# A change to a kernel

A Trainium2 kernel in raw Bass for eight cores. Each change is traced through the code before it is run; then its result is given, and at the end why.

## The inputs

From the reference program:

~~~python
kernel_name = 'mk_seq_postln_d2_jaxref_r8_3ec474'
~~~

The reference program's inputs, by name, type and shape, before any split over the cores:

~~~text
L0_attn_x: float32 [2, 1024, 128]
L0_attn_Wq: float32 [128, 128]
L0_attn_Wk: float32 [128, 128]
L0_attn_Wv: float32 [128, 128]
L0_attn_Wo: float32 [128, 128]
L0_attn_bo: float32 [128]
L0_ffn_q_w: float32 [128, 128]
L0_ffn_q_b: float32 [128]
L0_ffn_k_w: float32 [128, 64]
L0_ffn_k_b: float32 [64]
L0_ffn_v_w: float32 [128, 64]
L0_ffn_v_b: float32 [64]
L0_ffn_o_w: float32 [128, 128]
L0_ffn_o_b: float32 [128]
L0_ffn_router_w: float32 [128, 8]
L0_ffn_router_b: float32 [8]
L0_ffn_w1: float32 [8, 128, 256]
L0_ffn_b1: float32 [8, 256]
L0_ffn_w2: float32 [8, 256, 128]
L0_ffn_b2: float32 [8, 128]
L1_attn_Wq: float32 [16, 128, 64]
L1_attn_Wk: float32 [16, 128, 64]
L1_attn_Wv: float32 [16, 128, 64]
L1_attn_proj_w: float32 [128, 1024]
L1_attn_proj_b: float32 [128]
L1_ffn_gate_w: float32 [14, 128]
L1_ffn_w1: float32 [14, 128, 256]
L1_ffn_b1: float32 [14, 256]
L1_ffn_w2: float32 [14, 256, 128]
L1_ffn_b2: float32 [14, 128]
~~~

## The kernel

This version passes the check below. Parts that the changes do not touch are left out, as marked.

~~~python
from contextlib import ExitStack, contextmanager
import concourse.bass as bass
from concourse import mybir
F32 = mybir.dt.float32
F32R = mybir.dt.float32r
BF16 = mybir.dt.bfloat16
ALU = mybir.AluOpType
ACT = mybir.ActivationFunctionType
AX = mybir.AxisListType
P = 128
D = 128
B, S = 2, 1024
CORES = 8
SHARE = CORES // B
OWN = S // SHARE
OC = OWN // P
H = 16
BANK = 512
CB = BANK // P
CH = S // P
NB = S // BANK
G = 4
HG = H // G
HD = D // H
MROW = 0
ONE = HD
E0, E1 = 8, 14
F = 256
FC = F // P
HS = 64
XP = S // H
NP = OWN // XP
EPS = 1e-5
BIG = 1e30
class Phase:
    def __init__(self, nc, tag):
        self.nc, self.tag, self.buffers, self.semaphores = nc, tag, ExitStack(), []
    def sb(self, name, shape, dt=F32):
        return self.buffers.enter_context(self.nc.sbuf_tensor(f"{self.tag}_{name}", shape, dt))
    def sem(self, name):
        self.semaphores.append(self.nc.alloc_semaphore(name=f"{self.tag}_{name}"))
        return self.semaphores[-1]
    @contextmanager
    def block(self):
        with self.buffers:
            with self.nc.Block() as block:
                yield block
            self.nc.clear_and_free_semaphores(self.semaphores)
            self.nc.all_engine_barrier()
class Banks:
    def __init__(self, ph, tensors):
        self.full = [ph.sem(f"bank{i}_full") for i in range(len(tensors))]
        self.free = [ph.sem(f"bank{i}_free") for i in range(len(tensors))]
        self.tensors = tensors
    def place(self, n):
        return n % len(self.tensors), n // len(self.tensors)
    def claim(self, pe, place):
        b, i = place
        if i:
            pe.wait_ge(self.free[b], i)
        return self.tensors[b]
    def filled(self, eng, place):
        b, i = place
        eng.wait_ge(self.full[b], i + 1)
        return self.tensors[b]
    def read(self, eng, place):
        b, i = place
        eng.wait_ge(self.free[b], i + 1)
class Kept:
    def __init__(self, nc, stack):
        def sb(name, shape, dt=F32):
            return stack.enter_context(nc.sbuf_tensor(name, shape, dt))
# ... lines 73 to 84 left out
        self.s_out = nc.alloc_semaphore(name="output_stored")
        self.s_ex1 = nc.alloc_semaphore(name="second_experts_loaded")
        self.psum = stack.enter_context(nc.psum_tensor("psum", [P, 8, BANK], F32))
    def bank(self, i):
        return self.psum[:, i, :]
    def keep_warm(self, pe, times, cols=BANK, bank=7):
        for _ in range(times):
            pe.matmul(self.bank(bank)[:, 0:cols], self.maskq[:, 0:P], self.maskq[:, 0:cols], start=True, stop=True)
    def fill(self, pe, times, w):
        for _ in range(times):
            pe.matmul(w[:, 0:BANK], self.maskq[:, 0:P], self.maskq[:], start=True, stop=True)
    def load_table(self, act, function, i=0):
        act.activation(self.table[:, i:i + 1], self.ident[:, 0:1], function)
class HeadBuffers:
    def __init__(self, nc, stack, later):
        def sb(name, shape, dt=F32):
            return stack.enter_context(nc.sbuf_tensor(name, shape, dt))
# ... lines 102 to 105 left out
        self.hb = [sb(f"hb{i}", [P, 2]) for i in range(2)]
# ... lines 107 to 110 left out
        self.sums = sb("sums_sb", [P, HG])
        self.pack = sb("pack_sb", [P, 32])
# ... lines 113 to 123 left out
class Load:
    def __init__(self, K, hb, t):
        self.K, self.hb, self.t = K, hb, t
    def place(self, ph):
        self.mf = ph.sb("mask", [P, P])
        self.s_id, self.s_w, self.s_m, self.s_pick, self.s_zero, self.s_clear, self.s_small = (ph.sem(x) for x in (
            "identity", "weights", "masks", "rounded_constants", "zeros", "mask_cleared", "constants"))
        self.s_x = [ph.sem(f"x{n}") for n in range(NB)]
        self.s_t, self.s_xt = ph.sem("transposed"), ph.sem("transposes_out")
    def sync(self, sp):
        K, hb, t = self.K, self.hb, self.t
# ... lines 135 to 142 left out
        for dst, src in small:
            sp.dma_start(dst, src).then_inc(self.s_small, 16)
        sp.wait_ge(self.s_small, 16 * len(small))
    def gpsimd(self, pool):
        pool.memset(self.hb.v[:], 0.0).then_inc(self.s_zero, 1)
# ... lines 148 to 152 left out
        K, hb = self.K, self.hb
# ... lines 154 to 157 left out
        pool.tensor_copy(K.maskq[:, BANK - P:], self.mf[:])
        pool.wait_ge(self.s_pick, 16 * len(rounded))
    def vector(self, dve):
        K, hb = self.K, self.hb
        dve.memset(K.maskq[:], 0.0).then_inc(self.s_clear, 1)
        dve.memset(hb.mz[:].bitcast(F32), 0.0)
        dve.memset(hb.rr[:].bitcast(F32), 0.0)
        for n in range(NB):
            dve.wait_ge(self.s_t, n + 1)
            dve.tensor_copy(hb.XT[:, BANK * n:BANK * n + BANK], K.bank(6 + n)).then_inc(self.s_xt, 1)
    def tensor(self, pe):
        K, hb = self.K, self.hb
        pe.wait_ge(self.s_clear, 1)
        K.keep_warm(pe, 7, BANK - P)
        pe.wait_ge(self.s_id, 16)
        for n in range(NB):
            pe.wait_ge(self.s_x[n], 16)
            for c in range(CB):
                last = pe.transpose(K.bank(6 + n)[:, P * c:P * c + P], hb.X[:, CB * n + c, :], K.ident[:])
            last.then_inc(self.s_t, 1)
        pe.wait_ge(self.s_w, 48)
def project_phase(nc, K, hb, tag, layer, queries, load=None):
    ph = Phase(nc, tag)
    banks = Banks(ph, [K.bank(i) for i in range(6)])
    s_hi = ph.sem("hi_made")
    nq = queries.shape[1]
    width = min(BANK, nq)
# ... lines 185 to 189 left out
    weights, bias, vb = hb.hw[layer], hb.hb[layer], hb.vb[layer]
    rounded = [sum(kind < 2 for kind, _, _ in units[:n + 1]) for n in range(len(units))]
    with ph.block() as block:
        if load:
# ... lines 194 to 196 left out
        def _(pe):
            if load:
                load.tensor(pe)
            for n, (kind, a, cols) in enumerate(units):
                w = banks.claim(pe, banks.place(n))
                if load:
                    pe.wait_ge(load.s_xt, a // BANK + 1)
                if kind < 2:
                    last = pe.matmul(w[:, 0:cols], weights[:, kind, :], (queries if kind else hb.XT)[:, a:a + cols],
                                     start=True, stop=True)
                else:
# ... lines 208 to 212 left out
        def _(act):
            if load:
                act.wait_ge(load.s_clear, 1)
                act.activation(K.table[:, 0:1], K.maskq[:, 0:1], ACT.Identity)
                act.wait_ge(load.s_w, 48)
            for n, (kind, a, cols) in enumerate(units):
                if kind < 2:
                    w = banks.filled(act, banks.place(n))
                    act.activation(hb.hi[kind][:, a:a + cols], w[:, 0:cols], ACT.Identity,
                                   bias=bias[:, kind:kind + 1]).then_inc(s_hi, 1)
        @block.vector
        def _(dve):
            if load:
                load.vector(dve)
                dve.wait_ge(load.s_w, 48)
                dve.wait_ge(load.s_zero, 1)
            for n, (kind, a, cols) in enumerate(units):
                w = banks.filled(dve, banks.place(n))
                if kind < 2:
# ... lines 232 to 234 left out
                else:
                    c = a // P
                    last = dve.tensor_tensor(
                        hb.v[:, c:c + CB].rearrange("p c g (j r) -> p c (g j) r", r=32)[:, :, :, 0:HD],
                        w.rearrange("p (c h r) -> p c h r", c=CB, r=HD),
                        vb[:].rearrange("p (h r) -> p h r", r=HD).unsqueeze(1).broadcast_to([P, CB, H, HD]), ALU.add)
                last.then_inc(banks.free[n % 6], 1)
class Job:
    def __init__(self, g, q0, qw, causal):
        self.g, self.q0, self.qw, self.causal = g, q0, qw, causal
        self.chunks = range((q0 + qw) // P if causal else CH)
        self.halves = range(2 if self.chunks[-1] >= CB else 1)
        self.tiles = [(c, j, n) for c in self.chunks for n in (BANK // self.width(c),)
                      for j in range(0, HG, n)]
        self.maxima = [(c, x, j, n) for x in self.halves for c in range(qw // P)
                       for n in (BANK // self.keys(c, x),) for j in range(0, HG, n)]
    def first(self, c):
        return max(0, P * c - self.q0) if self.causal else 0
    def width(self, c):
        return self.qw - self.first(c)
    def at(self, c, i):
        w = self.width(c)
        return slice(i * w, i * w + w)
    def ends_diagonal(self, i):
        c, j, heads = self.tiles[i]
        return self.causal and P * c >= self.q0 and j + heads == HG
    def keys(self, c, x):
        return min(BANK, self.q0 + P * c + P - BANK * x) if self.causal else BANK
    def diagonal(self, c, x):
        return self.causal and BANK * x + self.keys(c, x) == self.q0 + P * c + P
def attention_steps(jobs, late):
    timed, made, last = [], set(), len(jobs) - 1
    lagging = []
    for n in range(last + 1):
        job, done = jobs[n], 0
        total = sum((HG + HG) * job.width(c) for c in job.chunks)
        for c in job.chunks:
            for i, (chunk, _, heads) in enumerate(job.tiles):
                if chunk == c:
                    timed.append((n + done / total, ("score", n, i)))
                    done += heads * job.width(c)
            lagging.append(("weigh", n, c))
            if len(lagging) > LAG:
                timed.append((n + done / total, lagging.pop(0)))
                done += HG * job.width(c)
                if n and c == LAG - 1:
                    timed.append((n + done / total, ("out", n - 1, 0)))
    timed += [(last + 1.1, weigh) for weigh in lagging] + [(last + 1.5, ("out", last, 0))]
    for n, job in enumerate(jobs):
        count = len(job.maxima)
        timed += [(n - 1 + MAX_FROM + (MAX_TO - MAX_FROM) * (i + 0.5) / count, ("max", n, i)) for i in range(count)]
        timed.append((n - 1 + TOP_AT, ("top", n, 0)))
        for x in job.halves:
            if (job.g, x) not in made:
                made.add((job.g, x))
                timed.append((n - 2 + KEYS_AT + 0.1 * x, ("keys", job.g, x)))
        timed.append((n - 2 + KEYS_AT + 0.25, ("queries", n, 0)))
        if n <= last - late:
            timed += [(n + 2 + RECIPROCAL_AT, ("reciprocal", n, 0)), (n + INVERSE_AT, ("inverse", n, 0))]
        else:
            timed += [(n + at, (kind, n, 0)) for kind, at in (("sums", 1.6), ("spread", 1.7), ("pack", 1.8))]
    return [s for _, s in sorted(timed, key=lambda x: x[0])]
MAX_FROM, MAX_TO, TOP_AT, KEYS_AT, RECIPROCAL_AT, INVERSE_AT = -0.3, 0.7, 0.8, 0.0, 0.1, 2.6
LAG = 2
WORK_STEPS = ("max", "top", "keys", "queries", "inverse", "sums", "spread", "pack")
WORK, TILES = 4, 3
RING, OUTPUTS = 3, 4
def attention_phase(nc, K, hb, tag, jobs, scale, late, ahead=(), clear=False):
    ph = Phase(nc, tag)
    kpad, qp, v, rr = hb.kpad, hb.qp, hb.v, hb.rr
    widest = max(job.qw for job in jobs)
    kc = [ph.sb(f"kc{i}", [P, BANK], F32R) for i in range(2)]
    pr = [ph.sb(f"pr{i}", [P, HG, widest]) for i in range(RING)]
    mx = ph.sb("mx", [P, 2, CB, 2, HG])
    oe = [ph.sb(f"oe{i}", [P, widest]) for i in range(OUTPUTS)]
    inv = [ph.sb(f"inv{i}", [P, widest]) for i in range(2)]
    ct = [ph.sb(f"ct{i}", [P, widest]) for i in range(2)]
    dn = ph.sb("dn", [P, 2, 16])
    rd = ph.sb("rd", [P, 16])
    inverses = [ph.sb(f"inverses{i}", [P, CB * HG]) for i in range(2)]
    rh = ph.sb("rh", [P, 2, 16], F32R)
    banks = Banks(ph, [K.bank(i) for i in range(WORK)])
    tiles = [K.bank(WORK + i) for i in range(TILES)]
    o_ps = K.bank(WORK + TILES)
    s_step = ph.sem("vector_step")
    s_mx = ph.sem("half_maxima")
    s_st, s_p, s_pv, s_oe = (ph.sem(x) for x in ("scores", "exp_done", "weighed", "outputs_read"))
    s_dn, s_rd, s_rr, s_ct = (ph.sem(x) for x in (
        "denominators_spread", "reciprocals", "reciprocals_back", "context"))
    s_ctc = [ph.sem(f"context_packed{i}") for i in range(2)]
    s_ahead = ph.sem("ahead")
    steps, last = attention_steps(jobs, late), len(jobs) - 1
    work = {s: banks.place(n) for n, s in enumerate(s for s in steps if s[0] in WORK_STEPS)}
    tile_no = {s[1:]: n for n, s in enumerate(s for s in steps if s[0] == "score")}
    chunk_no = {s[1:]: n for n, s in enumerate(s for s in steps if s[0] == "weigh")}
    keys_no = {s[1:]: n for n, s in enumerate(s for s in steps if s[0] == "keys")}
    s_kd = [ph.sem(f"keys_padded{i}") for i in range(len(keys_no))]
    DIRECT = len(jobs[0].halves)
    selected = {(s[1], jobs[s[1]].tiles[s[2]][0]): at for at, s in enumerate(
        s for s in steps if s[0] == "score" and jobs[s[1]].ends_diagonal(s[2]))}
    s_sel, s_clear = ph.sem("masked"), ph.sem("planes_cleared")
    chunk_tiles = {}
    for (n, i), at in tile_no.items():
        chunk_tiles[n, jobs[n].tiles[i][0]] = at + 1
    with ph.block() as block:
        @block.sync
        def _(sp):
            for kind, n, i in steps:
                if kind == "keys" and keys_no[n, i] >= DIRECT:
                    at, a = keys_no[n, i], slice(BANK * i, BANK * i + BANK)
                    banks.read(sp, work[kind, n, i])
                    if clear:
                        sp.wait_ge(s_clear, at - DIRECT + 1)
                    for j in range(HG):
                        r = slice(32 * j, 32 * j + 32)
                        sp.dma_start(kpad[r, n, j, a].bitcast(F32), kc[at % 2][r, :].bitcast(F32)).then_inc(s_kd[at], 16)
                if kind == "out" and n <= last - late:
                    qw = jobs[n].qw
                    sp.wait_ge(s_oe, n + 1)
                    sp.dma_start(dn[:, n % 2, 0:qw // 32],
                                 oe[n % OUTPUTS][ONE::32, 0:qw].rearrange("j (a f) -> j a f", a=32)).then_inc(s_dn, 16)
                if kind == "reciprocal":
                    qw = jobs[n].qw
                    sp.wait_ge(s_rd, n + 1)
                    if n:
                        banks.read(sp, work["inverse", n - 1, 0])
                    for part in range(2):
                        sp.dma_start(rr[ONE + part::32, 0:qw].bitcast(F32).rearrange("j (a f) -> j a f", a=32),
                                     rh[:, part, 0:qw // 32].bitcast(F32)).then_inc(s_rr, 16)
                if kind == "out" and n == 0:
                    for dst, src in ahead:
                        sp.dma_start(dst, src).then_inc(s_ahead, 16)
                if kind == "inverse":
                    job = jobs[n]
                    sp.wait_ge(s_ct, n + 1)
                    for j in range(HG):
                        sp.dma_start(hb.ctc[HD * (HG * job.g + j):HD * (HG * job.g + j + 1), job.q0:job.q0 + job.qw],
                                     ct[n % 2][32 * j:32 * j + HD, 0:job.qw]).then_inc(s_ctc[n % 2], 16)
            for i in range(2):
                sp.wait_ge(s_ctc[i], 16 * HG * len(jobs[i:last - late + 1:2]))
            if ahead:
                sp.wait_ge(s_ahead, 16 * len(ahead))
        @block.gpsimd
        def _(pool):
            zero = pool.to_reg(0.0)
            if clear:
                for g, x in [k for k in keys_no if keys_no[k] >= DIRECT]:
                    pool.memset(kpad[:, g, :, BANK * x:BANK * x + BANK].bitcast(F32), 0.0).then_inc(s_clear, 1)
            for s in steps:
                kind, n, i = s
                if kind == "score" and jobs[n].ends_diagonal(i):
                    c = jobs[n].tiles[i][0]
                    x = pr[chunk_no[n, c] % RING][:, :, jobs[n].first(c):jobs[n].first(c) + P]
                    pool.wait_ge(s_p, chunk_tiles[n, c])
                    pool.affine_select(x, x, [[0, HG], [1, P]], ALU.is_ge, zero, base=0,
                                       channel_multiplier=-1).then_inc(s_sel, 1)
                if kind == "inverse":
                    job = jobs[n]
                    banks.read(pool, work[s])
                    if n >= 2:
                        pool.wait_ge(s_ctc[n % 2], 16 * HG * (n // 2))
                    pool.tensor_tensor(ct[n % 2][:, 0:job.qw], oe[n % OUTPUTS][:, 0:job.qw], inv[n % 2][:, 0:job.qw],
                                       ALU.mult).then_inc(s_ct, 1)
        @block.scalar
        def _(act):
            K.load_table(act, ACT.Exp)
            for s in steps:
                kind, n, i = s
                if kind == "keys":
                    at = keys_no[n, i]
                    if at == 0:
# ... lines 406 to 411 left out
                    elif at >= DIRECT:
# ... lines 413 to 415 left out
                        act.activation(kc[at % 2][:], w, ACT.Identity,
                                       bias=hb.onerow[:, HG:]).then_inc(banks.free[work[s][0]], 1)
                if kind in ("queries", "top"):
                    job, w = jobs[n], banks.filled(act, work[s])
                    act.activation(qp[:, job.g, job.q0:job.q0 + job.qw], w[:, 0:job.qw], ACT.Copy)\
                       .then_inc(banks.free[work[s][0]], 1)
                if kind == "score":
                    job = jobs[n]
                    c, j, heads = job.tiles[i]
                    at, a, w = tile_no[n, i], job.first(c), job.width(c)
                    act.wait_ge(s_st, at + 1)
                    if chunk_no[n, c] >= RING:
# ... lines 428 to 431 left out
                if kind == "out":
                    act.wait_ge(s_pv, chunk_no[n, jobs[n].chunks[-1]] + 1)
                    if n >= OUTPUTS:
                        act.wait_ge(s_ct, n - OUTPUTS + 1)
                    act.activation(oe[n % OUTPUTS][:, 0:jobs[n].qw], o_ps[:, 0:jobs[n].qw], ACT.Copy).then_inc(s_oe, 1)
                if kind == "pack":
                    job, w = jobs[n], banks.filled(act, work[s])
                    r = slice(32 * job.g, 32 * job.g + 32)
                    act.activation(hb.ctc[r, job.q0:job.q0 + job.qw], w[r, 0:job.qw], ACT.Copy)\
                       .then_inc(banks.free[work[s][0]], 1)
                if kind == "inverse":
                    w = banks.filled(act, work[s])
                    if n >= 2:
                        act.wait_ge(s_ct, n - 1)
                    act.activation(inv[n % 2][:, 0:jobs[n].qw], w[:, 0:jobs[n].qw], ACT.Copy)\
                       .then_inc(banks.free[work[s][0]], 1)
        @block.vector
        def _(dve):
            for s in steps:
                kind, n, i = s
                if kind == "keys" and 0 < keys_no[n, i] < DIRECT:
                    w, at = banks.filled(dve, work[s]), keys_no[n, i]
                    for j in range(HG):
# ... lines 455 to 457 left out
                    dve.sem_inc(banks.free[work[s][0]], 1)
                if kind == "sums":
                    w, cols = banks.filled(dve, work[s]), HG * (jobs[n].qw // P)
                    dve.reciprocal(inverses[n % 2][:, 0:cols], w[:, 0:cols]).then_inc(banks.free[work[s][0]], 1)
                if kind == "spread":
                    w, qw = banks.filled(dve, work[s]), jobs[n].qw
                    if n - 2 > last - late:
                        banks.filled(dve, work["pack", n - 2, 0])
                    elif n >= 2:
                        dve.wait_ge(s_ctc[n % 2], 16 * HG * (n // 2))
                    dve.tensor_tensor(ct[n % 2][:, 0:qw], oe[n % OUTPUTS][:, 0:qw], w[:, 0:qw], ALU.mult)\
                       .then_inc(banks.free[work[s][0]], 1)
                if kind == "max":
                    job = jobs[n]
                    c, x, j, heads = job.maxima[i]
                    w, keys = banks.filled(dve, work[s]), job.keys(c, x)
                    mz = hb.mz[:, n % 2]
                    if n >= 2 and i == 0:
                        banks.filled(dve, work["top", n - 2, 0])
                    dst = mx[:, n % 2, c, x, j:j + heads] if len(job.halves) == 2 else \
                        mz[:, c, 32 * j + MROW:32 * (j + heads):32]
                    if job.diagonal(c, x):
                        for h in range(heads):
                            last_read = dve.tensor_tensor_reduce(
                                w[:, keys * h:keys * h + keys], w[:, keys * h:keys * h + keys], K.maskq[:, BANK - keys:], -1.0, BIG,
                                ALU.add, ALU.min, dst[:, h:h + 1])
                    else:
                        last_read = dve.reduce_max(dst, w[:, 0:heads * keys].rearrange("p (j k) -> p j k", j=heads),
                                                   AX.X, negate=True)
                    last_read.then_inc(banks.free[work[s][0]], 1)
                    if len(job.halves) == 2 and i == len(job.maxima) - 1:
                        for unit in range(max(0, i - WORK + 1), i + 1):
                            banks.read(dve, work["max", n, unit])
                        dve.tensor_tensor(mz[:, 0:job.qw // P, MROW::32], mx[:, n % 2, 0:job.qw // P, 0, :],
                                          mx[:, n % 2, 0:job.qw // P, 1, :], ALU.min).then_inc(s_mx, 1)
                if kind == "reciprocal":
                    f = jobs[n].qw // 32
                    dve.wait_ge(s_dn, 16 * (n + 1))
                    dve.reciprocal(rd[:, 0:f], dn[:, n % 2, 0:f]).then_inc(s_step, 1)
                    if n:
                        dve.wait_ge(s_rr, 32 * n)
                    dve.wait_ge(s_step, 2 * n + 1)
                    dve.tensor_copy(rh[:, 0, 0:f], rd[:, 0:f]).then_inc(s_step, 1)
                    dve.wait_ge(s_step, 2 * n + 2)
                    dve.tensor_tensor(rh[:, 1, 0:f], rd[:, 0:f], rh[:, 0, 0:f].bitcast(F32), ALU.subtract)\
                       .then_inc(s_rd, 1)
        @block.tensor
        def _(pe):
            pairs = 0
            for s in steps:
                kind, n, i = s
                if kind == "keys":
                    w = banks.claim(pe, work[s])
                    pe.matmul(w, hb.pick[:, 0, n], hb.hi[0][:, BANK * i:BANK * i + BANK], start=True, stop=False)
                    pe.matmul(w, hb.pick[:, 1, n], hb.lo[0][:, BANK * i:BANK * i + BANK], start=False,
                              stop=True).then_inc(banks.full[work[s][0]], 1)
                if kind in ("queries", "top"):
                    job, w = jobs[n], banks.claim(pe, work[s])
                    a = slice(job.q0, job.q0 + job.qw)
                    if kind == "top" and len(job.halves) == 2:
                        pairs += 1
                        pe.wait_ge(s_mx, pairs)
                    elif kind == "top":
                        for unit in range(max(0, len(job.maxima) - WORK), len(job.maxima)):
                            banks.read(pe, work["max", n, unit])
                    pe.matmul(w[:, 0:job.qw], hb.pick[:, 2, job.g], hb.hi[1][:, a], start=True, stop=False)
                    last_pass = pe.matmul(w[:, 0:job.qw], hb.pick[:, 3, job.g], hb.lo[1][:, a], start=False,
                                          stop=kind == "queries")
                    if kind == "top":
                        for c in range(job.qw // P):
                            last_pass = pe.matmul(w[:, P * c:P * c + P], hb.mz[:, n % 2, c, :], K.identr[:], start=False,
                                                  stop=c == job.qw // P - 1)
                    last_pass.then_inc(banks.full[work[s][0]], 1)
                if kind == "max":
                    job = jobs[n]
                    c, x, j, heads = job.maxima[i]
                    w, keys = banks.claim(pe, work[s]), job.keys(c, x)
                    if n + i == 0:
                        K.keep_warm(pe, 14 if clear else 5)
                    if i == 0:
                        banks.read(pe, work["queries", n, 0])
                        for y in job.halves:
                            pe.wait_ge(s_kd[keys_no[job.g, y]], HG if keys_no[job.g, y] < DIRECT else 16 * HG)
                    for h in range(heads):
                        q = job.q0 + P * c
                        last = pe.matmul(w[:, keys * h:keys * h + keys], qp[:, job.g, q:q + P],
                                         kpad[:, job.g, j + h, BANK * x:BANK * x + keys], start=True, stop=True)
                    last.then_inc(banks.full[work[s][0]], 1)
                if kind == "score":
                    job = jobs[n]
                    c, j, heads = job.tiles[i]
                    at, a, w = tile_no[n, i], job.first(c), job.width(c)
                    if i == 0:
                        banks.read(pe, work["top", n, 0])
                    if at >= TILES:
                        pe.wait_ge(s_p, at - TILES + 1)
                    for h in range(heads):
                        last = pe.matmul(tiles[at % TILES][:, job.at(c, h)], kpad[:, job.g, j + h, P * c:P * c + P],
                                         qp[:, job.g, job.q0 + a:job.q0 + job.qw], start=True, stop=True)
                    last.then_inc(s_st, 1)
                if kind == "weigh":
                    job, c = jobs[n], i
                    a = job.first(c)
# ... lines 561 to 593 left out
                if kind == "inverse":
                    w = banks.claim(pe, work[s])
                    pe.wait_ge(s_rr, 32 * (n + 1))
                    pe.matmul(w[:, 0:jobs[n].qw], hb.sel[:], rr[:, 0:jobs[n].qw], start=True,
                              stop=True).then_inc(banks.full[work[s][0]], 1)
WARM = 14
def norm_phase(nc, K, tag, X, XT, add, hb=None, out=None, split=False, router=None):
    ph = Phase(nc, tag)
    chunks = X.shape[1]
# ... lines 603 to 619 left out
    with ph.block() as block:
        @block.sync
        def _(sp):
            if out is not None:
                ov = out.rearrange("(c p) d -> p c d", p=P)
                for n in range(nb):
                    sp.wait_ge(s_x, n + 1)
                    sp.dma_start(ov[:, cb * n:cb * n + cb, :], X[:, cb * n:cb * n + cb, :]).then_inc(K.s_out, 16)
                sp.wait_ge(K.s_out, 16 * nb)
        @block.gpsimd
        def _(pool):
            for n in range(nb):
                xs = X[:, cb * n:cb * n + cb, :]
                other = xs if add == "moe" else K.acc[:] if add == "clip" else bias.unsqueeze(1).broadcast_to([P, cb, D])
                pool.tensor_tensor(z[:, n], xs, other, ALU.add).then_inc(s_z, 1)
        @block.scalar
        def _(act):
            def evacuate(n):
                w = banks.filled(act, banks.place(n))
                a = slice(cols * n, cols * n + cols)
                last = act.activation(XT[:, a], w[:, 0:cols], ACT.Copy)
                if split:
                    last.then_inc(s_xt, 1)
                    last = act.activation(K.xh[:, a], w[:, 0:cols], ACT.Copy)
                    last.then_inc(s_xh, 1)
                    act.wait_ge(s_xh, n + 1)
                    act.sem_inc(banks.free[n % 2], 1)
                else:
                    last.then_inc(banks.free[n % 2], 1)
# ... lines 649 to 660 left out
            if add == "context":
                w = banks.filled(act, banks.place(nb))
                act.activation(K.xto[:], w[:, 0:OWN], ACT.Copy).then_inc(banks.free[nb % 2], 1)
        @block.vector
        def _(dve):
            steps = [0]
            def then(ins):
                steps[0] += 1
                ins.then_inc(s_v, 1)
                dve.wait_ge(s_v, steps[0])
# ... lines 671 to 743 left out
def route_phase(nc, K, hb, tag, rw):
    ph = Phase(nc, tag)
    mt = ph.sb("mt", [D, OWN])
    s_y, s_mt, s_xh = ph.sem("projected"), ph.sem("mt"), ph.sem("rounded")
    w = K.bank(0)[:, 0:OWN]
    with ph.block() as block:
        @block.tensor
        def _(pe):
            pe.matmul(w, hb.hw[1][:, 3, :], hb.ctc[:, 0:OWN], start=True, stop=True).then_inc(s_y, 1)
            K.keep_warm(pe, 8)
            pe.wait_ge(s_mt, 1)
            for c in range(OC):
                pe.matmul(K.bank(6)[:, P * c:P * c + rw.shape[1]], mt[:, P * c:P * c + P], rw[:], start=True, stop=True)
        @block.scalar
        def _(act):
            act.wait_ge(s_y, 1)
            act.activation(mt[:], w, ACT.Identity, bias=hb.ob[:]).then_inc(s_mt, 1)
            act.activation(K.xh[:], w, ACT.Identity, bias=hb.ob[:]).then_inc(s_xh, 1)
        @block.vector
        def _(dve):
            dve.wait_ge(s_mt, 1)
            dve.wait_ge(s_xh, 1)
            dve.tensor_tensor(K.xl[:], mt[:], K.xh[:].bitcast(F32), ALU.subtract)
class Experts:
    def __init__(self, nc, stack, tag, experts):
        def sb(name, shape, dt=F32):
            return stack.enter_context(nc.sbuf_tensor(f"{tag}_{name}", shape, dt))
        self.n = experts
        self.w1 = sb("w1", [D, experts, F])
        self.w2 = sb("w2", [P, experts, FC, D])
        self.b1 = sb("b1", [P, experts, FC])
        self.b2 = sb("b2", [P, D])
    def split_buffers(self, nc, stack):
        self.w1h, self.w1l = (stack.enter_context(nc.sbuf_tensor(f"w1{x}_{self.n}", [D, self.n, F], F32R)) for x in "hl")
    def loads(self, t, n):
        loads = [(self.b1[:], t[f"b1_{n}"]), (self.b2[:], t[f"b2_{n}"])]
        for e in range(self.n):
            loads += [(self.w1[:, e, :], t[f"w1_{n}"][e]),
                      (self.w2[:, e], t[f"w2_{n}"][e].rearrange("(c p) d -> p c d", p=P))]
        return loads
def experts_phase(nc, K, ex, tag, weights, floor, plus, ahead=(), later=(), split=False):
    ph = Phase(nc, tag)
    E = ex.n
# ... lines 787 to 799 left out
    s_comb, s_ct, s_ctr, s_b, s_acc = (ph.sem(x) for x in ("combine", "combine_t", "combine_t_read", "bias", "added"))
    s_g, s_dn, s_wh = ph.sem("gelu"), ph.sem("down"), ph.sem("w1_rounded")
    s_ahead = ph.sem("ahead")
    DOWN = len(down_ps)
    def over(x):
        return x.unsqueeze(2).broadcast_to([P, OC, E])
    with ph.block() as block:
        @block.sync
        def _(sp):
            for dst, src in ahead:
                sp.dma_start(dst, src).then_inc(s_ahead, 16)
            for dst, src in later:
                sp.dma_start(dst, src).then_inc(K.s_ex1, 16)
            if ahead:
                sp.wait_ge(s_ahead, 16 * len(ahead))
        @block.gpsimd
        def _(pool):
            pool.memset(comb[:], 0.0).then_inc(s_comb, 1)
            for e in range(0 if split else E):
                pool.wait_ge(s_wh, e + 1)
                pool.tensor_tensor(ex.w1l[:, e, :], ex.w1[:, e, :], ex.w1h[:, e, :].bitcast(F32),
                                   ALU.subtract).then_inc(s_ws, 1)
        @block.scalar
        def _(act):
# ... lines 824 to 829 left out
            for e in range(E):
                w = up_banks.filled(act, up_banks.place(e))
                if e >= 2:
                    act.wait_ge(s_dn, e - 1)
                for f in range(FC):
                    last = act.activation(hid[e % 2][:, f, :], w[:, OWN * f:OWN * f + OWN], ACT.Gelu,
# ... lines 836 to 839 left out
                if e == 1:
                    act.wait_ge(s_ct, 1)
                    act.activation(combt[:], K.bank(7)[:, 0:OWN].rearrange("p (c t) -> p c t", c=OC),
                                   ACT.Copy).then_inc(s_ctr, 1)
        @block.vector
        def _(dve):
            steps = [0]
            def then(ins):
                steps[0] += 1
                ins.then_inc(s_v, 1)
                dve.wait_ge(s_v, steps[0])
# ... lines 851 to 877 left out
            for e in range(E):
                dve.wait_ge(s_dn, e + 1)
                for c in range(OC):
                    dve.wait_ge(s_acc, OC * e + c + 1)
# ... lines 882 to 884 left out
        def _(pe):
            def up(e):
                if not split:
                    pe.wait_ge(s_ws, e + 1)
                w = up_banks.claim(pe, up_banks.place(e))
                for f in range(FC):
                    a, r = slice(P * f, P * f + P), slice(OWN * f, OWN * f + OWN)
                    pe.matmul(w[:, r], ex.w1h[:, e, a], K.xh[:], start=True, stop=False)
                    pe.matmul(w[:, r], ex.w1h[:, e, a], K.xl[:], start=False, stop=False)
                    last = pe.matmul(w[:, r], ex.w1l[:, e, a], K.xh[:], start=False, stop=True)
                last.then_inc(up_banks.full[e % 3], 1)
            def down(e):
                up_banks.read(pe, up_banks.place(e))
                pe.wait_ge(s_g, (FC - 1) * (e + 1))
                if e >= DOWN:
                    pe.wait_ge(s_acc, OC * (e - DOWN + 2))
                for c in range(OC):
                    for f in range(FC):
                        last = pe.matmul(down_ps[e % DOWN][:, P * c:P * c + P], hid[e % 2][:, f, P * c:P * c + P],
                                         ex.w2[:, e, f, :], start=(f == 0), stop=(f == FC - 1))
                last.then_inc(s_dn, 1)
            up(0)
            up(1)
            for e in range(E):
                if e < E - 2:
                    up(e + 2)
                if e == min(2, E - 1):
                    pe.wait_ge(s_comb, 2)
                    for c in range(OC):
                        last = pe.transpose(K.bank(7)[:, P * c:P * c + P], comb[:, c, :], K.ident[:])
                    last.then_inc(s_ct, 1)
                    pe.wait_ge(s_ctr, 1)
                    for c in range(OC):
# ... lines 918 to 920 left out
class RowWeights:
    def __init__(self, nc, stack):
        def sb(name, shape):
            return stack.enter_context(nc.sbuf_tensor(name, shape, F32))
        self.wq = sb("wq", [D, H * HS])
        self.wk = sb("wk", [D, H * HS])
        self.wv = sb("wv", [D, H * HS])
        self.pw = sb("pw", [P, H // 2, D])
ROW_TILES = [(c, x) for c in range(CH) for x in (1, 0) if x or c < CB]
ROW_MAXIMA = [(c, x) for c in range(CH - 1, -1, -1) for x in (0, 1) if c >= CB or not x]
ROW_PROJECTIONS = [(kind, h) for kind in "qkv" for h in range(2)]
ROW_WORK, ROW_SCORES = 4, 2
ROW_WORK_STEPS = ("project", "max", "top", "denominators", "out")
def row_tile(c, x):
    return max(BANK * x, P * c), BANK * x + BANK
def row_steps():
    timed, lagging = [], []
    for n in range(NP):
        done, total = 0, sum(4 * (S - P * c) for c in range(CH))
# ... lines 940 to 958 left out
ROW_LAG = 2
ROW_MAX_FROM, ROW_MAX_TO, ROW_TOP_AT = 0.05, 0.95, (0.99, 0.85)
ROW_DENOMINATORS_AT = (1.05, 1.4), (0.93, 1.4)
def rows_phase(nc, K, rw, tag, scale, spare, ex, loaded):
    ph = Phase(nc, tag)
# ... lines 964 to 974 left out
    vd = [nc.dram_tensor(f"{tag}_values{i}", [P * H, HS], F32).ap() for i in range(OC)]
# ... lines 976 to 985 left out
    TILES, UNITS = len(ROW_TILES), len(ROW_MAXIMA)
    chunk_tiles = {c: i + 1 for i, (c, _) in enumerate(ROW_TILES)}
    def heads(x, rows, h, odd):
        return x[rows, :].rearrange("p (t i) -> p i t", i=H)[:, 8 * h + odd:8 * h + 8:2, :]
    with ph.block() as block:
# ... lines 991 to 1061 left out
        def _(dve):
            dve.wait_ge(s_const, 2)
            for s in steps:
# ... lines 1065 to 1075 left out
                if kind == "max":
# ... lines 1077 to 1088 left out
                    if (c, x) == (CB, 1):
                        banks.read(dve, work[s])
                        dve.tensor_tensor(mz[:, n % 2, CB:, HS], mx[:, n % 2, :, 0], mx[:, n % 2, :, 1],
                                          ALU.min).then_inc(s_mx, 1)
                if kind == "weigh" and i:
                    if i == 1:
# ... lines 1095 to 1099 left out
                if kind == "denominators":
# ... lines 1101 to 1103 left out
                    a = slice(BANK // 2 * i, BANK // 2 * i + BANK // 2)
                    dve.reciprocal(ri[:, a], w[:, 0:BANK // 2]).then_inc(banks.free[work[s][0]], 1)
                    if i:
                        for x in range(2):
# ... lines 1108 to 1114 left out
        def _(pe):
            for s in steps:
# ... lines 1117 to 1143 left out
                if kind == "top":
# ... lines 1145 to 1149 left out
                    else:
                        for unit in range(UNITS - ROW_WORK, UNITS):
                            banks.read(pe, work["max", n, unit])
                    for c in range(CB):
                        last = pe.matmul(w[:, P * c:P * c + P], mz[:, n % 2, CB * i + c, :], K.identr[:],
                                         start=True, stop=True)
                    last.then_inc(banks.full[work[s][0]], 1)
                if kind == "score":
                    c, x = ROW_TILES[i]
                    a, b = row_tile(c, x)
                    at, pair, s0 = TILES * n + i, n // 2, S * (n % 2)
                    if i < 2:
                        pe.wait_ge(s_kb, 16 * (pair + 1))
                        pe.wait_ge(s_one, pair + 1)
                        banks.read(pe, work["top", n, x])
                    if at >= ROW_SCORES:
                        pe.wait_ge(s_p, at - ROW_SCORES + 1)
                    w = tiles[at % ROW_SCORES]
                    pe.matmul(w[:, 0:b - a], ka[pair][:, s0 + P * c:s0 + P * c + P], qa[pair][:, s0 + a:s0 + b],
                              start=True, stop=False)
                    pe.matmul(w[:, 0:b - a], kb[pair][0:HS + 1, s0 + P * c:s0 + P * c + P],
                              qb[pair][0:HS + 1, s0 + a:s0 + b], start=False, stop=True).then_inc(s_st, 1)
                if kind == "weigh":
                    pe.wait_ge(s_sel, CH * n + i + 1)
                    if i == 0:
# ... lines 1175 to 1192 left out
                    last.then_inc(banks.full[work[s][0]], 1)
                if kind == "out":
                    w = banks.claim(pe, work[s])
                    if n == OC - 1:
                        K.keep_warm(pe, 12, bank=ROW_WORK)
                    pe.wait_ge(s_on, 2 * n + 2)
                    for e in range(H // 2):
                        for m in range(2):
                            last = pe.matmul(w[HS * m:HS * m + HS, 0:D], on[2 * n + m][:, e::H // 2], rw.pw[:, e, :],
                                             start=(e == 0), stop=(e == H // 2 - 1))
                    last.then_inc(banks.full[work[s][0]], 1)
def build(nc, t):
    with ExitStack() as stack:
        K = Kept(nc, stack)
        ex0 = Experts(nc, stack, "ex0", E0)
        layer0 = ExitStack()
        hb = HeadBuffers(nc, layer0, ex0)
        project_phase(nc, K, hb, "project0", 0, hb.XT, Load(K, hb, t))
        small = [(hb.hw[1][:], t["hw1"]), (hb.hb[1][:], t["hb1"]), (hb.vb[1][:], t["vb1"].partition_broadcast(P)),
                 (hb.bo[:], t["bo0"].partition_broadcast(P)), (hb.ob[:], t["ob1"]), (hb.own[:], t["own"]),
                 (K.pb[:], t["pb2"].partition_broadcast(P))]
        for i, (w, b, rank) in enumerate(K.router):
            small += [(w[:], t[f"rw{i}"]), (b[:], t[f"rb{i}"].partition_broadcast(P)), (rank[:], t[f"rank{i}"])]
        attention_phase(nc, K, hb, "attn0", [Job(g, q0, qw, True) for q0, qw, g in CAUSAL_ORDER], HD ** -0.5, 3, small,
                        clear=True)
        norm_phase(nc, K, "norm0", hb.X, hb.XT, "context", hb=hb)
        project_phase(nc, K, hb, "project1", 1, K.xto[:])
        attention_phase(nc, K, hb, "attn1", [Job(g, 0, OWN, False) for g in range(G)], (HD // 2) ** -0.5, 2,
                        ex0.loads(t, 0))
        route_phase(nc, K, hb, "route0", K.router[0][0])
        layer0.close()
        with ExitStack() as layer1:
            ex1 = Experts(nc, layer1, "ex1", E1)
            rw = RowWeights(nc, layer1)
            second = ex1.loads(t, 1)
            ex1.split_buffers(nc, layer1)
            with ExitStack() as moe0:
                ex0.split_buffers(nc, moe0)
                experts_phase(nc, K, ex0, "moe0", K.router[0], 0.0, 1e-8, later=second,
                              ahead=[(rw.wq[:], t["wq2"]), (rw.wk[:], t["wk2"]),
                                     (rw.wv[:], t["wv2"]), (rw.pw[:], t["pw2"])])
            norm_phase(nc, K, "norm1", K.xo, K.xto, "moe")
            rows_phase(nc, K, rw, "attn2", HS ** -0.5, ex0.w1, ex1, 16 * len(second))
            norm_phase(nc, K, "norm2", K.xo, K.xto, "rows", split=True, router=K.router[1][0])
            experts_phase(nc, K, ex1, "moe1", K.router[1], 1e-10, 0.0, split=True)
        norm_phase(nc, K, "norm3", K.xo, K.xto, "clip", out=t["out"])
CAUSAL_ORDER = [(0, BANK, 0)] + [(BANK, BANK, g) for g in range(G)] + [(0, BANK, g) for g in range(1, G)]
def kernel(**inputs):
    import numpy as np
    import concourse.bacc as bacc
    from concourse.bass_utils import run_bass_kernel_spmd
    a = {n: np.asarray(v) for n, v in inputs.items()}
    f32 = np.float32
    def head_columns(w, stride, hd):
        out = np.zeros(w.shape[:-1] + (H, HD), f32)
        out[..., :hd] = w.reshape(w.shape[:-1] + (H, stride))[..., :hd]
        return out.reshape(w.shape[:-1] + (H * HD,))
    def head_weights(wk, bk, wq, bq, wv, bv, wo, hd):
        return (np.stack([head_columns(wk, hd, hd), head_columns(wq, HD, hd), head_columns(wv, hd, hd),
                          head_columns(wo.T, hd, hd).T], axis=1),
                np.stack([head_columns(bk, hd, hd), head_columns(bq, HD, hd)], axis=1), head_columns(bv, hd, hd))
    zero = np.zeros(D, f32)
    rows = np.arange(P)
    later = rows[:, None] < rows[None, :]
    pick = np.zeros((P, 4, G, P), f32)
    for g in range(G):
        for j in range(HG):
            for r in range(HD):
                src, dst = HD * (HG * g + j) + r, 32 * j + r
                pick[src, 0, g, [dst + HD, dst + 3 * HD]] = 1.0
                pick[src, 1, g, dst + 2 * HD] = 1.0
                pick[src, 2, g, [dst + HD, dst + 2 * HD]] = 1.0
                pick[src, 3, g, dst + 3 * HD] = 1.0
    hw0, hb0, vb0 = head_weights(a["L0_attn_Wk"], zero, a["L0_attn_Wq"], zero, a["L0_attn_Wv"], zero, a["L0_attn_Wo"], HD)
    lat = D // 2
    hw1, hb1, vb1 = head_weights(a["L0_ffn_k_w"], a["L0_ffn_k_b"], a["L0_ffn_q_w"], a["L0_ffn_q_b"], a["L0_ffn_v_w"],
                                 a["L0_ffn_v_b"], a["L0_ffn_o_w"][:lat], HD // 2)
    wq, wk, wv = (a[f"L1_attn_W{x}"].transpose(1, 0, 2) for x in "qkv")
    arrays = {
# ... lines 1272 to 1275 left out
        "pick": pick,
        "sel": ((rows[:, None] // 32 == rows[None, :] // 32) & (rows[:, None] % 32 // 2 == ONE // 2)).astype(f32),
        "sums": ((rows[:, None] // 32 == np.arange(HG)) & (rows[:, None] % 32 == ONE)).astype(f32),
        "pack": ((rows[:, None] // 32 == np.arange(32) // HD) & (rows[:, None] % 32 == np.arange(32) % HD)).astype(f32),
        "hw0": hw0, "hb0": hb0, "vb0": vb0, "bo0": a["L0_attn_bo"],
        "hw1": hw1, "hb1": hb1, "vb1": vb1, "ob1": a["L0_ffn_o_b"].reshape(D, 1),
        "rw0": a["L0_ffn_router_w"],
        "rb0": a["L0_ffn_router_b"],
        "rank0": np.tile(np.arange(E0, 0, -1, dtype=f32), (P, 1)),
# ... lines 1285 to 1291 left out
        "rank1": np.tile(np.arange(E1, 0, -1, dtype=f32), (P, 1)),
    }
    for n, layer in enumerate(("L0_ffn", "L1_ffn")):
        experts = a[f"{layer}_b2"].shape[0]
        arrays[f"w1_{n}"] = a[f"{layer}_w1"]
# ... lines 1297 to 1299 left out
    each = [{"x": a["L0_attn_x"][i // SHARE], "own": np.tile(np.eye(SHARE, dtype=f32)[i % SHARE], (P, 1))}
            for i in range(CORES)]
    nc = bacc.Bacc("TRN2", target_bir_lowering=False, num_devices=1)
    feeds, tensors = [{} for _ in range(CORES)], {}
    for name in list(arrays) + ["x", "own"]:
# ... lines 1305 to 1307 left out
        tensors[name] = nc.dram_tensor(f"in_{name}", per_core[0].shape, mybir.dt.from_np(per_core[0].dtype),
                                       kind="ExternalInput").ap()
    tensors["out"] = nc.dram_tensor("out", (OWN, D), F32, kind="ExternalOutput").ap()
    build(nc, tensors)
    result = run_bass_kernel_spmd(nc, feeds, core_ids=list(range(CORES)))
    return np.concatenate([result.results[i]["out"] for i in range(CORES)]).reshape(B, S, D)
~~~

## The check

Each version is built for the chip and then run in the instruction-level simulator with its race detector on. The run must end, and the outputs must be finite and agree with the reference within bounds. A version can fail by a data race, a semaphore race, a deadlock, NaN or inf, wrong values, a read of memory that it has not written, or a refusal by the build. The simulator fills memory that was never written with NaN and refuses most reads of bytes that still belong to an earlier tile.

## Change 1, to the kernel above

~~~diff
--- before.py
+++ after.py
@@ -263,38 +263,49 @@
     def diagonal(self, c, x):
         return self.causal and BANK * x + self.keys(c, x) == self.q0 + P * c + P
 def attention_steps(jobs, late):
-    timed, made, last = [], set(), len(jobs) - 1
-    lagging = []
-    for n in range(last + 1):
-        job, done = jobs[n], 0
-        total = sum((HG + HG) * job.width(c) for c in job.chunks)
+    last, starts = len(jobs) - 1, [0]
+    for job in jobs:
+        starts.append(starts[-1] + sum(job.width(c) for c in job.chunks) / BANK)
+    starts.append(starts[-1] + 1)
+    def at(n, share):
+        n = min(n, last + 1)
+        return starts[0] + (n + share) * (starts[1] - starts[0]) if n < 0 else \
+            starts[n] + share * (starts[n + 1] - starts[n])
+    timed, made, lagging, outs = [], set(), [], {}
+    for n, job in enumerate(jobs):
+        done, total = 0, sum((HG + HG) * job.width(c) for c in job.chunks)
         for c in job.chunks:
             for i, (chunk, _, heads) in enumerate(job.tiles):
                 if chunk == c:
-                    timed.append((n + done / total, ("score", n, i)))
+                    timed.append((at(n, done / total), ("score", n, i)))
                     done += heads * job.width(c)
             lagging.append(("weigh", n, c))
             if len(lagging) > LAG:
-                timed.append((n + done / total, lagging.pop(0)))
+                timed.append((at(n, done / total), lagging.pop(0)))
                 done += HG * job.width(c)
                 if n and c == LAG - 1:
-                    timed.append((n + done / total, ("out", n - 1, 0)))
-    timed += [(last + 1.1, weigh) for weigh in lagging] + [(last + 1.5, ("out", last, 0))]
+                    outs[n - 1] = at(n, done / total)
+    timed += [(at(last + 1, 0.1), weigh) for weigh in lagging]
+    outs[last] = at(last + 1, 0.5)
+    timed += [(outs[n], ("out", n, 0)) for n in outs]
     for n, job in enumerate(jobs):
         count = len(job.maxima)
-        timed += [(n - 1 + MAX_FROM + (MAX_TO - MAX_FROM) * (i + 0.5) / count, ("max", n, i)) for i in range(count)]
-        timed.append((n - 1 + TOP_AT, ("top", n, 0)))
+        for i in range(count):
+            share = MAX_FROM + (MAX_TO - MAX_FROM) * (i + 0.5) / count
+            timed.append((at(n - 2, 1 + share) if share < 0 else at(n - 1, share), ("max", n, i)))
+        timed.append((at(n - 1, TOP_AT), ("top", n, 0)))
         for x in job.halves:
             if (job.g, x) not in made:
                 made.add((job.g, x))
-                timed.append((n - 2 + KEYS_AT + 0.1 * x, ("keys", job.g, x)))
-        timed.append((n - 2 + KEYS_AT + 0.25, ("queries", n, 0)))
+                timed.append((at(n - 2, KEYS_AT + 0.1 * x), ("keys", job.g, x)))
+        timed.append((at(n - 2, KEYS_AT + 0.25), ("queries", n, 0)))
         if n <= last - late:
-            timed += [(n + 2 + RECIPROCAL_AT, ("reciprocal", n, 0)), (n + INVERSE_AT, ("inverse", n, 0))]
+            timed += [(outs[n] + RECIPROCAL_AFTER, ("reciprocal", n, 0)), (outs[n] + INVERSE_AFTER, ("inverse", n, 0))]
         else:
-            timed += [(n + at, (kind, n, 0)) for kind, at in (("sums", 1.6), ("spread", 1.7), ("pack", 1.8))]
+            timed += [(outs[n] + 0.2 * i + 0.2, (kind, n, 0)) for i, kind in enumerate(("sums", "spread", "pack"))]
     return [s for _, s in sorted(timed, key=lambda x: x[0])]
-MAX_FROM, MAX_TO, TOP_AT, KEYS_AT, RECIPROCAL_AT, INVERSE_AT = -0.3, 0.7, 0.8, 0.0, 0.1, 2.6
+MAX_FROM, MAX_TO, TOP_AT, KEYS_AT = -0.3, 0.7, 0.8, 0.0
+RECIPROCAL_AFTER, INVERSE_AFTER = 2.5, 4.5
 LAG = 2
 WORK_STEPS = ("max", "top", "keys", "queries", "inverse", "sums", "spread", "pack")
 WORK, TILES = 4, 3
@@ -319,8 +330,8 @@
     s_step = ph.sem("vector_step")
     s_mx = ph.sem("half_maxima")
     s_st, s_p, s_pv, s_oe = (ph.sem(x) for x in ("scores", "exp_done", "weighed", "outputs_read"))
-    s_dn, s_rd, s_rr, s_ct = (ph.sem(x) for x in (
-        "denominators_spread", "reciprocals", "reciprocals_back", "context"))
+    s_dn = [ph.sem(f"denominators_spread{i}") for i in range(2)]
+    s_rd, s_rr, s_ct = (ph.sem(x) for x in ("reciprocals", "reciprocals_back", "context"))
     s_ctc = [ph.sem(f"context_packed{i}") for i in range(2)]
     s_ahead = ph.sem("ahead")
     steps, last = attention_steps(jobs, late), len(jobs) - 1
@@ -352,7 +363,7 @@
                     qw = jobs[n].qw
                     sp.wait_ge(s_oe, n + 1)
                     sp.dma_start(dn[:, n % 2, 0:qw // 32],
-                                 oe[n % OUTPUTS][ONE::32, 0:qw].rearrange("j (a f) -> j a f", a=32)).then_inc(s_dn, 16)
+                                 oe[n % OUTPUTS][ONE::32, 0:qw].rearrange("j (a f) -> j a f", a=32)).then_inc(s_dn[n % 2], 16)
                 if kind == "reciprocal":
                     qw = jobs[n].qw
                     sp.wait_ge(s_rd, n + 1)
@@ -492,7 +503,7 @@
                                           mx[:, n % 2, 0:job.qw // P, 1, :], ALU.min).then_inc(s_mx, 1)
                 if kind == "reciprocal":
                     f = jobs[n].qw // 32
-                    dve.wait_ge(s_dn, 16 * (n + 1))
+                    dve.wait_ge(s_dn[n % 2], 16 * (n // 2 + 1))
                     dve.reciprocal(rd[:, 0:f], dn[:, n % 2, 0:f]).then_inc(s_step, 1)
                     if n:
                         dve.wait_ge(s_rr, 32 * n)
@@ -1217,7 +1228,7 @@
                         clear=True)
         norm_phase(nc, K, "norm0", hb.X, hb.XT, "context", hb=hb)
         project_phase(nc, K, hb, "project1", 1, K.xto[:])
-        attention_phase(nc, K, hb, "attn1", [Job(g, 0, OWN, False) for g in range(G)], (HD // 2) ** -0.5, 2,
+        attention_phase(nc, K, hb, "attn1", [Job(g, q0, qw, False) for q0, qw, g in OWN_ORDER], (HD // 2) ** -0.5, 3,
                         ex0.loads(t, 0))
         route_phase(nc, K, hb, "route0", K.router[0][0])
         layer0.close()
@@ -1236,7 +1247,9 @@
             norm_phase(nc, K, "norm2", K.xo, K.xto, "rows", split=True, router=K.router[1][0])
             experts_phase(nc, K, ex1, "moe1", K.router[1], 1e-10, 0.0, split=True)
         norm_phase(nc, K, "norm3", K.xo, K.xto, "clip", out=t["out"])
-CAUSAL_ORDER = [(0, BANK, 0)] + [(BANK, BANK, g) for g in range(G)] + [(0, BANK, g) for g in range(1, G)]
+CAUSAL_ORDER = [(0, BANK // 2, 0), (BANK // 2, BANK // 2, 0)] + [(BANK, BANK, g) for g in range(G)] + [(0, BANK, g) for g in range(1, G - 1)] + \
+               [(BANK // 2, BANK // 2, G - 1), (0, BANK // 2, G - 1)]
+OWN_ORDER = [(0, P, 0), (P, P, 0)] + [(0, OWN, g) for g in range(1, G - 1)] + [(0, P, G - 1), (P, P, G - 1)]
 def kernel(**inputs):
     import numpy as np
     import concourse.bacc as bacc
~~~

### Trace

**Step 1. The diff, hunk by hunk.**
- `attention_steps`: step times become weighted by job length (`starts`, `at`). "out" times go into `outs`. "reciprocal" and "inverse" come at `outs[n]` plus 2.5 and 4.5. The late trio comes at `outs[n]` plus 0.2, 0.4 and 0.6.
- Constants: `RECIPROCAL_AT, INVERSE_AT` are replaced by `RECIPROCAL_AFTER, INVERSE_AFTER = 2.5, 4.5`.
- `s_dn` becomes two semaphores by parity. The sync increment and the vector wait are both altered.
- attn1: jobs from `OWN_ORDER` (six), `late` 2 to 3.
- `CAUSAL_ORDER`: ten jobs, with 256-wide ones at both ends. attn0 keeps `late` 3.

**Step 2. Job tables for attn0.** Jobs (q0, qw, g): 0 (0,256,0), 1 (256,256,0), 2 to 5 (512,512,0..3), 6 (0,512,1), 7 (0,512,2), 8 (256,256,3), 9 (0,256,3). `last` is 9, so `n <= last - late` means n ≤ 6.
Widths of job 1 by chunk: 256, 256, 256, 128. Tiles hold 2, 2, 2 and 4 heads, all within 512 columns. Its `keys` are 384 and 512, one head each. Job 0 has keys 128 and 256, hence 4 and 2 heads. `DIRECT` is `len(jobs[0].halves)`, still 1. The shapes fit.

**Step 3. The time base.** Job lengths (sum of widths / 512): 0.75, 1.75, 6.5 four times, 2.5, 2.5, 1.75, 0.75. `starts` = 0, 0.75, 2.5, 9, 15.5, 22, 28.5, 31, 33.5, 35.25, 36, 37.
`outs[n-1]` is set at c == 1 of job n, where `done/total` is (w0+w1)/sum of widths. So `outs` = 1.75, 4.5, 11, 17.5, 24, 30.25, 32.75, 34.5, 36.0, 36.5. For outs[6]: job 7 has 896/1280 = 0.7, and 31 + 0.7·2.5 = 32.75. For outs[8]: job 9 has share 1, giving 36. For outs[9]: `at(10, 0.5)` = 36.5.

**Step 4. Does moving "out" after the loop put it behind the next weigh into `o_ps`?** With equal times the stable sort now places "out" n-1 after the first score of chunk 2. The weigh of (n, 0) is timed after all that chunk's scores, which is strictly later. In job 9, which has two chunks, out 8 is at 36 and the remaining weighs are at 36.1. The order of "out" against weigh stays the same in the step list.

**Step 5. `s_dn` by parity.** Sync increments `s_dn[n % 2]` by 16 per "out" with n ≤ 6. Vector waits `16 * (n // 2 + 1)`: n=0 gives 16, n=5 gives 48 from outs 1, 3, 5, and n=6 gives 64 from 0, 2, 4, 6. Slot reuse: out n+2 rewrites `dn[:, n % 2]`. Sync has by then passed "reciprocal" n with `sp.wait_ge(s_rd, n + 1)`, provided that step comes first. The reciprocals are at 4.25, 7, 13.5, 20, 26.5, 32.75, 35.25. rec 0 (4.25) is before out 2 (11), and rec 4 (26.5) is before out 6 (32.75). The Trainium skill warns that two DMAs in flight on one semaphore can satisfy a wait early; the split answers that.

**Step 6. Inverse times against their users.** Inverses 0 to 6 are at 6.25, 9, 15.5, 22, 28.5, 34.75, 37.25.
`rr` reuse: sync at "reciprocal" n waits for inverse n-1. rec 6 at 35.25 follows inverse 5 at 34.75, and earlier pairs have wider gaps.
`oe` reuse: scalar at "out" n ≥ 4 waits `s_ct, n - OUTPUTS + 1`. out 9 (36.5) needs inverses 0 to 5, the last at 34.75. That holds, and out 4 to out 8 need earlier ones.

**Step 7. Does any late "spread" need an inverse that stands later in the list?** Vector's code: `if n - 2 > last - late: banks.filled(dve, work["pack", n - 2, 0])`, `elif n >= 2: dve.wait_ge(s_ctc[n % 2], 16 * HG * (n // 2))`.
- n=7: 5 > 6 is false, so it waits `s_ctc[1]` ≥ 16·4·3 = 192, from inverses 1, 3, 5. Spread 7 is at 34.9, after inverse 5 at 34.75.
- n=8: 6 > 6 is false, so it waits `s_ctc[0]` ≥ 16·4·4 = 256. The only increments are sync's under "inverse", 64 per job, for n = 0, 2, 4, 6. All four are needed, inverse 6 included.
Spread 8 is at 36 + 0.4 = 36.4. Inverse 6 is at 32.75 + 4.5 = 37.25. The producer stands after the consumer.

**Step 8. Can inverse 6 still run while vector waits?** The tail of work steps is sums 8 (36.2), spread 8 (36.4), pack 8 (36.6), sums 9 (36.7), spread 9 (36.9), pack 9 (37.1), inverse 6 (37.25). Max, top, keys and queries are all earlier.
With `WORK` 4 and `place` taking n modulo 4, calling spread 8 place k makes pack 9 place k+4, the same bank, and inverse 6 place k+5.
The tensor engine issues steps in list order. To claim that bank for pack 9 it needs the release of spread 8, by `pe.wait_ge(self.free[b], i)`. That increment hangs on vector's `tensor_tensor` into `ct[0]`, which follows the blocked `s_ctc[0]` wait. The tensor code for spread and pack is left out (561 to 593), but the claim at pack 9 is what the ring demands, and pack 8 would naturally wait for `ct` sooner still.
Scalar gives a second edge: its "pack" 8 is `banks.filled`, ahead of "inverse" 6 in its queue.
The loop is: vector spread 8 → `s_ctc[0]` at 256 → sync inverse 6 → `s_ct` → pool → scalar's `inv` → tensor inverse 6 → tensor pack 9 → vector spread 8. No timing opens it.

**Step 9. The old list for comparison.** With eight jobs and late 3, inverse 4 stood at 6.6 and spread 6 at 7.7, so the required order held. Short closing jobs together with the fixed 4.5 delay reverse it.

**Step 10. attn1.** Six jobs, `starts` 0, 2, 4, 8, 12, 14, 16, 17, `outs` 2.5, 5, 9, 12.5, 14.5, 16.5. Inverse 2 is at 13.5, before spread 4 at 14.9, which waits for inverses 0 and 2. Spread 3 at 12.9 waits for inverse 1 at 9.5. This side is ordered.

**Step 11. Weighing.** The `s_dn` split, slot reuse and shapes hold as printed. The one fault is in attn0's tail, and it is a closed cycle on every schedule, since each engine follows the same list. The forecast is a stop in attn0: vector waiting at spread 8 for `s_ctc[0]` to reach 256, with the value at most 192.

Verdict before the run: it deadlocks (chance of passing: 4 in 100).

### Result

The version deadlocked.

~~~text
DeadlockException: Deadlock detected!
simulate(): machine quiescent with 29 timeline(s) still parked — deadlock:
  core 0 I-1412: parked on SemWait { wait: SyncWait { sync_type: semaphore, id: 121, ant_name: Some("attn0_context_packed0"), wait_mode: sem_ge_imm, wait_value: Some(256), wait_reg: None }, receive_overhead_ns: 7 }
  core 0 I-2643: parked on SemWait { wait: SyncWait { sync_type: semaphore, id: 108, ant_name: Some("attn0_bank2_free"), wait_mode: sem_ge_imm, wait_value: Some(48), wait_reg: None }, receive_overhead_ns: 29 }
  core 0 I-317: parked on SemWait { wait: SyncWait { sync_type: semaphore, id: 120, ant_name: Some("attn0_context"), wait_mode: sem_ge_imm, wait_value: Some(7), wait_reg: None }, receive_overhead_ns: 0 }
[cut]
~~~

## Trying a fix

Steps 7 and 8 found it: vector's spread 8 waits `attn0_context_packed0` for 256, tensor waits `attn0_bank2_free` for 48, sync's inverse 6 waits `attn0_context` for 7. The message is cut. Inverse `n` should be listed before spread `n + 2`.

~~~diff
--- before.py
+++ after.py
@@ -301,5 +301,6 @@
         timed.append((at(n - 2, KEYS_AT + 0.25), ("queries", n, 0)))
         if n <= last - late:
-            timed += [(outs[n] + RECIPROCAL_AFTER, ("reciprocal", n, 0)), (outs[n] + INVERSE_AFTER, ("inverse", n, 0))]
+            timed += [(outs[n] + RECIPROCAL_AFTER, ("reciprocal", n, 0)),
+                      (min(outs[n] + INVERSE_AFTER, outs[n + 2] + 0.3), ("inverse", n, 0))]
         else:
             timed += [(outs[n] + 0.2 * i + 0.2, (kind, n, 0)) for i, kind in enumerate(("sums", "spread", "pack"))]
~~~

Only inverse 6 of attn0 moves, from 37.25 to 36.3: after reciprocal 6 at 35.25 and sums 8 at 36.2, before spread 8 at 36.4. Its bank then waits only for the release of sums 7. Both calls have `late` 3, so `outs[n + 2]` exists. The six jobs of attn1 keep their times, but the run has not reached them; a fault there, or in the left-out lines for spread and pack, is the remaining risk. Chance of passing: 87 in 100.

The patched version passed the check.

The pass confirms that the reversed order was what stopped attn0 and that attn1 ends with agreeing values; the patched version was not run on a chip. The patch cures the fault, giving up part of inverse 6's 4.5 delay. "Its bank then waits only for the release of sums 7" is false: inverse 6, now number 190, follows number 186, spread 7 or top 9, both at 34.9. Step 8's pack 9 claim rests on left-out lines.

## Why change 1 failed

The rule comes from the code: each engine walks one `steps` list, so a step that is waited on should stand no later in it than the wait; a later one can run only if no engine that it needs is held up by that wait, and here inverse 6 needs engines that are. The old constants protected these lines: for every job `n`, inverse `n` at `n` + 2.6 stood ahead of spread `n + 2` at `n` + 3.7. A chip would hang too: the Trainium skill's hang page lists an unsatisfiable set of semaphore waits as a cause (not run).

The trace in hindsight. Step 7 decided it. Step 8 rested partly on left-out tensor lines and said so. The message confirms its bank edge, but does not tell a wait at pack 8 for the release of spread 8 from pack 9's claim, since both would ask for the same count. The wait on `attn0_context` settles that inverse 6 had not run.

The patched version settles that the split `s_dn`, the new job orders and attn1's ordering hold together in the simulator; none of them was run alone.

To carry over. When a change retimes a step list that all engines walk in order, or shortens its closing jobs, compute the list times of the last jobs and check that each counted wait has all its producers no later in the list, or that no engine which a later producer needs is held up by the wait.
